# A change to a kernel

A Trainium2 kernel in raw Bass. Each change is traced through the code before it is run; then its result is given, and at the end why.

## The inputs

The reference program's inputs, by name, type and shape:

~~~text
L0_attn_x: float32 [8, 1024, 512]
L0_attn_time_decay: float32 [512]
L0_attn_time_first: float32 [512]
L0_attn_time_mix_k: float32 [1, 1, 512]
L0_attn_time_mix_v: float32 [1, 1, 512]
L0_attn_time_mix_r: float32 [1, 1, 512]
L0_attn_Wk: float32 [512, 512]
L0_attn_Wv: float32 [512, 512]
L0_attn_Wr: float32 [512, 512]
L0_attn_Wo: float32 [512, 512]
L0_ffn_scores: float32 [2048, 8]
L0_ffn_expert_weights: float32 [2048, 2]
L0_ffn_top_experts: int32 [2048, 2]
L0_ffn_w1: float32 [512, 4096]
L0_ffn_w2: float32 [4096, 512]
L0_c: float32 [8, 512]
L0_wmod: float32 [512, 3072]
~~~

## The kernel

This version passes the check below. Parts that the changes do not touch are left out, as marked.

~~~python
from contextlib import ExitStack
import concourse.bass as bass
from concourse import mybir
P = 128
F32 = mybir.dt.float32
F32R = mybir.dt.float32r
ALU = mybir.AluOpType
ACT = mybir.ActivationFunctionType
EPS = 1e-5
LN_EXP_SET = 6
NEG_HUGE = -1e38
GATE_FLOOR = 0.25
B, T, C = 8, 1024, 512
CT = C // P
ST = 512
TT_ = ST // P
STEPS = B * T // ST
NTOK = 2048
PIECES = NTOK // (2 * P)
FT = 4
FH = 4096
GROUPS = FH // (FT * P)
CHUNKS = NTOK // ST
TOKT = NTOK // P
MK, MV, MR, MO = range(4)
SCALE1, SHIFT1, SCALE2, SHIFT2 = range(4)
def setup(nc, io, per, scratch):
    with ExitStack() as ctx:
        def sb(name, shape, dt=F32):
            return ctx.enter_context(nc.sbuf_tensor(name, shape, dt))
        def sem(name):
            return ctx.enter_context(nc.semaphore(name))
        wraw = sb("wraw", [P, 4, CT, C])
        wmod = sb("wmod", [P, CT, 6 * C])
        c_in = sb("c_in", [B, C])
        c_exp = sb("c_exp", [B, C])
        chan_rows = sb("chan_rows", [5 * CT, P])
        c_den = sb("c_den", [B, C])
        c_rec = sb("c_rec", [B, C])
        c_silu = sb("c_silu", [B, C])
        siluT = sb("siluT", [P, CT, B])
        g_sign = sb("g_sign", [B, 2, C])
        g_neg = sb("g_neg", [B, 2, C])
        g_abs = sb("g_abs", [B, 2, C])
        g_min = sb("g_min", [B, 2, C])
        g_row = sb("g_row", [B, 2, C])
        wt_ps = ctx.enter_context(nc.psum_tensor("wt_ps", [P, 2, C], F32))
        chan_ps = ctx.enter_context(nc.psum_tensor("chan_ps", [P, C], F32))
        st_ps = ctx.enter_context(nc.psum_tensor("st_ps", [P, C], F32))
        mod_ps = ctx.enter_context(nc.psum_tensor("mod_ps", [P, 4, CT, B], F32))
        gate_ps = ctx.enter_context(nc.psum_tensor("gate_ps", [P, 2, C], F32))
        w_loaded = [sem(f"w_loaded{m}") for m in range(4)]
        wmod_loaded = sem("wmod_loaded")
        c_loaded = sem("c_loaded")
        chan_loaded = sem("chan_loaded")
        chan_in_psum = sem("chan_in_psum")
        chan_ready = sem("chan_ready")
        ident_zero = sem("ident_zero")
        ident_ready = sem("ident_ready")
        wt_in_psum = sem("wt_in_psum")
        wt_ready = sem("wt_ready")
        c_exp_ready = sem("c_exp_ready")
        silu_step = sem("silu_step")
        silu_in_psum = sem("silu_in_psum")
        siluT_ready = sem("siluT_ready")
        mod_in_psum = sem("mod_in_psum")
        gate_in_psum = sem("gate_in_psum")
        gate_step = sem("gate_step")
        gates_stored = sem("gates_stored")
        decay_ready = sem("decay_ready")
        const_ready = sem("const_ready")
        block = ctx.enter_context(nc.Block())
        @block.sync
        def _(sp):
            sp.dma_start(c_in[:], io["c"]).then_inc(c_loaded, 16)
            for m, name in enumerate(("Wk", "Wv", "Wr", "Wo")):
                sp.dma_start(wraw[:, m], io[name].rearrange("(t p) c -> p t c", p=P)).then_inc(w_loaded[m], 16)
            sp.wait_ge(gate_step, 5)
            sp.dma_start(scratch["gates"].rearrange("g b c -> b g c"), g_row[:]).then_inc(gates_stored, 16)
            sp.wait_ge(gates_stored, 16)
        @block.gpsimd
        def _(pool):
            pool.memset(per["ident"][:], 0.0).then_inc(ident_zero, 1)
            pool.memset(per["eps"][:], EPS).then_inc(const_ready, 1)
            pool.wait_ge(ident_zero, 1)
            pool.affine_select(out=per["ident"][:], in_=per["ident"][:], compare_op=ALU.not_equal, fill=1.0, base=0,
                               pattern=[[-1, P]], channel_multiplier=1).then_inc(ident_ready, 1)
        @block.scalar
        def _(act):
            act.dma_start(wmod[:], io["wmod"].rearrange("(k p) n -> p k n", p=P)).then_inc(wmod_loaded, 16)
            for i, name in enumerate(("mix_k", "mix_v", "mix_r", "decay", "first")):
                act.dma_start(chan_rows[i * CT:(i + 1) * CT, :], io[name].rearrange("(c p) -> c p", p=P)
                              ).then_inc(chan_loaded, 16)
            act.add_instruction(mybir.InstLoadActFuncSet(name=nc.get_next_instruction_name(),
                                                         act_func_set_id=LN_EXP_SET, ins=[], outs=[]))
            act.wait_ge(c_loaded, 16)
            act.activation(c_exp[:], c_in[:], ACT.Exp, scale=-1.0).then_inc(c_exp_ready, 1)
            act.wait_ge(chan_ready, 1)
            act.activation(per["neg_w"][:], per["chan"][:, 3, :], ACT.Exp).then_inc(decay_ready, 1)
            for n in range(0, 16, 2):
                act.wait_ge(wt_in_psum, n + 1)
                act.activation(per["wT"][:, n // CT, n % CT, :], wt_ps[:, n % 2, :], ACT.Copy).then_inc(wt_ready, 1)
        @block.tensor
        def _(pe):
            pe.wait_ge(ident_ready, 1)
            pe.wait_ge(chan_loaded, 80)
            nc.tensor.transpose(chan_ps[:, 0:5 * CT], chan_rows[:], per["ident"][0:5 * CT, 0:5 * CT]
                                ).then_inc(chan_in_psum, 1)
            pe.wait_ge(silu_step, 3)
            for k in range(CT):
                last = nc.tensor.transpose(st_ps[:, k * B:(k + 1) * B], c_silu[:, k * P:(k + 1) * P],
                                           per["ident"][0:B, 0:B])
            last.then_inc(silu_in_psum, 1)
            n = 0
            for m in range(4):
                pe.wait_ge(w_loaded[m], 16)
                for c in range(CT):
                    if n >= 2:
                        pe.wait_ge(wt_ready if n % 2 == 0 else per["wt_ready_v"], (n - 2) // 2 + 1)
                    for t in range(CT):
                        last = nc.tensor.transpose(wt_ps[:, n % 2, t * P:(t + 1) * P],
                                                   wraw[:, m, t, c * P:(c + 1) * P], per["ident"][:])
                    last.then_inc(wt_in_psum, 1)
                    n += 1
            pe.wait_ge(wmod_loaded, 16)
            pe.wait_ge(siluT_ready, 1)
            for q, col in ((SCALE1, 1), (SHIFT1, 0), (SCALE2, 4), (SHIFT2, 3)):
                for c in range(CT):
                    for k in range(CT):
                        last = nc.tensor.matmul(mod_ps[:, q, c, :],
                                                wmod[:, k, col * C + c * P:col * C + (c + 1) * P],
                                                siluT[:, k, :], start=(k == 0), stop=(k == CT - 1))
            last.then_inc(mod_in_psum, 1)
            for g, col in ((0, 2), (1, 5)):
                for k in range(CT):
                    last = nc.tensor.matmul(gate_ps[0:B, g, :], siluT[:, k, :], wmod[:, k, col * C:(col + 1) * C],
                                            start=(k == 0), stop=(k == CT - 1))
            last.then_inc(gate_in_psum, 1)
        @block.vector
        def _(dve):
            dve.wait_ge(c_exp_ready, 1)
            nc.vector.tensor_scalar(c_den[:], c_exp[:], 1.0, None, ALU.add).then_inc(silu_step, 1)
            dve.wait_ge(silu_step, 1)
            nc.vector.reciprocal(c_rec[:], c_den[:]).then_inc(silu_step, 1)
            dve.wait_ge(silu_step, 2)
            nc.vector.tensor_tensor(c_silu[:], c_in[:], c_rec[:], ALU.mult).then_inc(silu_step, 1)
            dve.wait_ge(silu_in_psum, 1)
            nc.vector.tensor_copy(siluT[:], st_ps[:, 0:CT * B].rearrange("p (k b) -> p k b", b=B)
                                  ).then_inc(siluT_ready, 1)
            dve.wait_ge(chan_in_psum, 1)
            nc.vector.tensor_copy(per["chan"][:], chan_ps[:, 0:5 * CT].rearrange("p (i c) -> p i c", c=CT)
                                  ).then_inc(chan_ready, 1)
            dve.wait_ge(chan_ready, 1)
            nc.vector.tensor_scalar(per["one_less_mix"][:], per["chan"][:, 0:3, :], -1.0, 1.0, ALU.mult, ALU.add
                                    ).then_inc(const_ready, 1)
            nc.vector.tensor_scalar(per["neg_u"][:], per["chan"][:, 4, :], -1.0, None, ALU.mult
                                    ).then_inc(const_ready, 1)
            dve.wait_ge(decay_ready, 1)
            nc.vector.tensor_scalar(per["w"][:], per["neg_w"][:], -1.0, None, ALU.mult).then_inc(const_ready, 1)
            for n in range(1, 16, 2):
                dve.wait_ge(wt_in_psum, n + 1)
                nc.vector.tensor_copy(per["wT"][:, n // CT, n % CT, :], wt_ps[:, n % 2, :]
                                      ).then_inc(per["wt_ready_v"], 1)
            dve.wait_ge(mod_in_psum, 1)
            for q in range(4):
                nc.vector.tensor_scalar(per["modT"][:, :, q, :].rearrange("p b c -> p c b"), mod_ps[:, q, :, :],
                                        1.0 if q in (SCALE1, SCALE2) else 0.0, None, ALU.add).then_inc(const_ready, 1)
            dve.wait_ge(gate_in_psum, 1)
            gate = gate_ps[0:B, :, :]
            nc.vector.tensor_scalar(g_sign[:], gate, 0.0, 2.0, ALU.is_ge, ALU.mult).then_inc(gate_step, 1)
            nc.vector.tensor_scalar(g_neg[:], gate, -1.0, None, ALU.mult).then_inc(gate_step, 1)
            dve.wait_ge(gate_step, 2)
            nc.vector.tensor_tensor(g_abs[:], gate, g_neg[:], ALU.max).then_inc(gate_step, 1)
            dve.wait_ge(gate_step, 3)
            nc.vector.tensor_scalar(g_min[:], g_abs[:], GATE_FLOOR, None, ALU.max).then_inc(gate_step, 1)
            dve.wait_ge(gate_step, 4)
            nc.vector.scalar_tensor_tensor(out=g_row[:], in0=g_sign[:], scalar=1.0, in1=g_min[:],
                                           op0=ALU.subtract, op1=ALU.mult).then_inc(gate_step, 1)
def attention(nc, io, per, scratch, out):
    with ExitStack() as ctx:
        def sb(name, shape, dt=F32):
            return ctx.enter_context(nc.sbuf_tensor(name, shape, dt))
        def sem(name):
            return ctx.enter_context(nc.semaphore(name))
        xin = sb("xin", [P, 2, TT_, C])
        xres = sb("xres", [P, TT_, C])
        gate = sb("gate", [P, C])
# ... lines 188 to 192 left out
        mod = sb("mod", [P, 4, CT])
        hT = sb("hT", [P, CT, ST + 1])
        mix = sb("mix", [P, 2, 3, CT, ST])
        state = sb("state", [P, 2, 3, 2, ST + 1])
        kb = sb("kb", [P, 2, 2, ST])
        vb = sb("vb", [P, 2, 2, ST])
        mb = sb("mb", [P, 2, 2, ST])
        eb = sb("eb", [P, 2, 2, ST])
        kp = sb("kp", [P, 2, ST])
        ha = sb("ha", [P, 2, ST])
        e1 = sb("e1", [P, 2, ST])
        ga = sb("ga", [P, 2, ST])
        gb = sb("gb", [P, 2, ST])
        yT = sb("yT", [P, 2, CT, ST])
        proj = [ctx.enter_context(nc.psum_tensor(f"proj{m}", [P, 2, ST], F32)) for m in range(3)]
        misc = ctx.enter_context(nc.psum_tensor("misc", [P, 2, ST], F32))
        x_loaded = [sem("x_loaded0"), sem("x_loaded1")]
# ... lines 210 to 221 left out
        hT_ready = sem("hT_ready")
# ... lines 223 to 259 left out
        block = ctx.enter_context(nc.Block())
        def over_batches(eng, batch):
            batch(0, first=True, last=False)
            with eng.Fori(1, B - 1) as b:
                batch(b, first=False, last=False)
            batch(B - 1, first=False, last=True)
        @block.sync
        def _(sp):
            def load_x(b, h):
                s = b * 2 + h
                sp.dma_start(xin[:, h], x_rows[bass.ds(s, 1)].rearrange("o p t c -> (o p) t c")
                             ).then_inc(x_loaded[h], 16)
            def residual(b, h, step, wait_stored):
                if wait_stored:
                    sp.wait_ge(out_stored, step * 16)
                sp.dma_start(xres[:], x_rows[bass.ds(step, 1)].rearrange("o p t c -> (o p) t c")
                             ).then_inc(xres_loaded, 16)
                if h == 0:
                    if wait_stored:
                        sp.wait_ge(gated_ready, step * 4)
                    sp.dma_start(gate[:], scratch["gates"][0, bass.ds(b, 1), :].to_broadcast([P, C])
                                 ).then_inc(gate_loaded, 16)
                sp.wait_ge(res_ready, step * 4 + 4)
                sp.dma_start(out_rows[bass.ds(step, 1)].rearrange("o p t c -> (o p) t c"), xres[:]
                             ).then_inc(out_stored, 16)
            load_x(0, 0)
            load_x(0, 1)
            def batch(b, first, last):
                for h in range(2):
                    s = b * 2 + h
                    if not last:
                        sp.wait_ge(xnT_in_psum, s * 4 + 4)
                        load_x(b + 1, h)
                    if not (first and h == 0):
                        if h == 0:
                            residual(b - 1, 1, s - 1, True)
                        else:
                            residual(b, 0, s - 1, not first)
            over_batches(sp, batch)
            residual(B - 1, 1, STEPS - 1, True)
            sp.wait_ge(out_stored, STEPS * 16)
        @block.scalar
        def _(act):
            def rstd_of(s):
                act.wait_ge(mv_ready, s * 4 + 4)
                nc.scalar.activation(lnv[:], mv[:, :, 1], ACT.Ln, bias=per["eps"][:, 0:1]).then_inc(lnv_ready, 1)
                act.wait_ge(lnv_ready, s + 1)
                nc.scalar.activation(rstd[:], lnv[:], ACT.Exp, scale=-0.5).then_inc(rstd_ready, 1)
            def normalise(s, h):
                act.wait_ge(nmr_ready, s + 1)
                for t in range(TT_):
                    nc.scalar.activation(xin[:, h, t], xin[:, h, t], ACT.Identity, bias=nmr[:, t:t + 1],
                                         scale=rstd[:, t:t + 1]).then_inc(xn_ready, 1)
            def modulate(s, h, b, first_step):
                act.wait_ge(mod_ready, b + 1)
                act.wait_ge(shift_ready, s + 1)
                if not first_step:
                    act.wait_ge(mix_ready, s * 12)
                for c in range(CT):
                    act.wait_ge(xnT_in_psum, s * 4 + c + 1)
                    nc.scalar.activation(hT[:, c, 1:ST + 1], misc[:, c % 2], ACT.Identity,
                                         bias=mod[:, SHIFT1, c:c + 1], scale=mod[:, SCALE1, c:c + 1]
                                         ).then_inc(hT_ready, 1)
            def mixprods(s, h, m, wait_free):
                if wait_free:
                    act.wait_ge(in_psum[m], s * 2 - 2)
                for c in range(CT):
                    if m == 0:
                        act.wait_ge(hT_ready, s * 4 + c + 1)
                    nc.scalar.activation(mix[:, h, m, c], hT[:, c, 1:ST + 1], ACT.Copy,
                                         scale=per["chan"][:, m, c:c + 1]).then_inc(mixprod_ready, 1)
            def evacuate_kv(u, q, m, old):
                act.wait_ge(in_psum[m], u + 1)
                if old:
                    if m == 0:
                        act.wait_ge(kp_ready, u - 1)
                    else:
                        act.wait_ge(n2_ready, u - 1)
                nc.scalar.activation((kb if m == 0 else vb)[:, q], proj[m][:], ACT.Copy
                                     ).then_inc(k_ready if m == 0 else v_ready, 1)
# ... lines 340 to 372 left out
            def inverse(u):
                act.wait_ge(logm_ready, u + 1)
                nc.scalar.activation(ga[:], ga[:], ACT.Exp, scale=-1.0).then_inc(inv_ready, 1)
            rstd_of(0)
            normalise(0, 0)
            modulate(0, 0, 0, True)
            for m in range(3):
                mixprods(0, 0, m, False)
            rstd_of(1)
            normalise(1, 1)
            for m in range(2):
                evacuate_kv(0, 0, m, False)
            evacuate_r(0, 0, False)
            def batch(b, first, last):
                for h in range(2):
                    s = b * 2 + h
                    u = b * 4 + 2 * h
                    ahead = not (last and h == 1)
                    nb = b + h
                    behind = not (first and h == 0)
                    exponentials(u, 0)
                    if not last:
                        rstd_of(s + 2)
                    if ahead:
                        modulate(s + 1, 1 - h, nb, False)
                        mixprods(s + 1, 1 - h, 0, behind)
                    evacuate_kv(u + 1, 1, 0, behind)
                    evacuate_kv(u + 1, 1, 1, behind)
                    log_den(u)
                    if ahead:
                        mixprods(s + 1, 1 - h, 1, behind)
                    inverse(u)
                    if ahead:
                        mixprods(s + 1, 1 - h, 2, behind)
                    evacuate_r(u + 1, 1, behind)
                    if not last:
                        normalise(s + 2, h)
                    exponentials(u + 1, 1)
                    if ahead:
                        evacuate_kv(u + 2, 0, 0, True)
                        evacuate_kv(u + 2, 0, 1, True)
                    log_den(u + 1)
                    inverse(u + 1)
                    if ahead:
                        evacuate_r(u + 2, 0, True)
            over_batches(act, batch)
        @block.tensor
        def _(pe):
            def transposes(s, h, cs, old):
                pe.wait_ge(xn_ready, s * 4 + 4)
                for c in cs:
                    if c >= 2:
                        pe.wait_ge(hT_ready, s * 4 + c - 1)
                    elif old:
                        pe.wait_ge(res_ready, s * 4 - 9 + c)
                    for t in range(TT_):
                        last = nc.tensor.transpose(misc[:, c % 2, t * P:(t + 1) * P], xin[:, h, t, c * P:(c + 1) * P],
                                                   per["ident"][:])
                    last.then_inc(xnT_in_psum, 1)
            def project(s, h, p, u, ms, old):
                for m in ms:
                    pe.wait_ge(mix_ready, s * 12 + 4 * m + 4)
                    if old:
                        pe.wait_ge((k_ready, v_ready, absr_ready)[m], u)
                    for i in range(2):
                        d = 2 * p + i
                        for c in range(CT):
                            last = nc.tensor.matmul(proj[m][:, i], per["wT"][:, m, c, d * P:(d + 1) * P],
                                                    mix[:, h, m, c], start=(c == 0), stop=(c == CT - 1))
                    last.then_inc(in_psum[m], 1)
            def out_project(s, h, ahead):
                pe.wait_ge(y_ready, s * 2 + 2)
                for t in range(TT_):
                    if t >= 2:
                        pe.wait_ge(res_ready, s * 4 + t - 1)
                    elif ahead:
                        pe.wait_ge(hT_ready, s * 4 + 8 + t + 3)
                    else:
                        pe.wait_ge(res_ready, s * 4 - 1 + t)
                    for c in range(CT):
                        last = nc.tensor.matmul(misc[:, t % 2], yT[:, h, c, t * P:(t + 1) * P], per["wT"][:, MO, c, :],
                                                start=(c == 0), stop=(c == CT - 1))
                    last.then_inc(o_in_psum, 1)
            transposes(0, 0, range(CT), False)
            project(0, 0, 0, 0, range(3), False)
            def batch(b, first, last):
                for h in range(2):
                    s = b * 2 + h
                    u = b * 4 + 2 * h
                    ahead = not (last and h == 1)
                    if ahead:
                        if first:
                            pe.wait_ge(hT_ready, s * 4 + 4)
                        transposes(s + 1, 1 - h, range(0, 2), not first)
                    project(s, h, 1, u + 1, range(0, 1), True)
                    if ahead:
                        transposes(s + 1, 1 - h, range(2, 4), not first)
                    project(s, h, 1, u + 1, range(1, 3), True)
                    if not (first and h == 0):
                        out_project(s - 1, 1 - h, ahead)
                    if ahead:
                        project(s + 1, 1 - h, 0, u + 2, range(3), True)
            over_batches(pe, batch)
            out_project(STEPS - 1, 1, False)
        @block.vector
        def _(dve):
            def stats(s, h, x_count, old):
                dve.wait_ge(x_loaded[h], x_count)
                if old:
                    dve.wait_ge(xn_ready, s * 4)
                for t in range(TT_):
                    nc.vector.bn_stats(bn6[:, t], xin[:, h, t]).then_inc(bn_ready, 1)
            def aggregate():
                for t in range(TT_):
                    nc.vector.bn_aggr(mv[:, t], bn6[:, t]).then_inc(mv_ready, 1)
            def neg_mean_rstd(s):
                dve.wait_ge(mv_ready, s * 4 + 4)
                dve.wait_ge(rstd_ready, s + 1)
                nc.vector.scalar_tensor_tensor(out=nmr[:], in0=mv[:, :, 0], scalar=-1.0, in1=rstd[:],
                                               op0=ALU.mult, op1=ALU.mult).then_inc(nmr_ready, 1)
            def shift(s, h, first_step, stats_after):
                if not first_step:
                    dve.wait_ge(mix_ready, s * 12)
                if stats_after is not None:
                    dve.wait_ge(bn_ready, stats_after * 4 + 4)
                if h == 0:
                    nc.vector.memset(hT[:, :, 0], 0.0).then_inc(shift_ready, 1)
                else:
                    dve.wait_ge(hT_ready, s * 4)
                    nc.vector.tensor_copy(hT[:, :, 0], hT[:, :, ST]).then_inc(shift_ready, 1)
            def batch_mod(b, wait_free):
                if wait_free:
                    dve.wait_ge(hT_ready, b * 8)
                nc.vector.tensor_copy(mod[:], per["modT"][:, bass.ds(b, 1), :, :].rearrange("p o q c -> p (o q) c")
                                      ).then_inc(mod_ready, 1)
            def add_shifted(s, h, m):
                for c in range(CT):
                    if m == 0 and c == 0:
                        dve.wait_ge(shift_ready, s + 1)
                    dve.wait_ge(mixprod_ready, s * 12 + 4 * m + c + 1)
                    nc.vector.scalar_tensor_tensor(out=mix[:, h, m, c], in0=hT[:, c, 0:ST],
                                                   scalar=per["one_less_mix"][:, m, c:c + 1], in1=mix[:, h, m, c],
                                                   op0=ALU.mult, op1=ALU.add).then_inc(mix_ready, 1)
# ... lines 516 to 571 left out
            def residual(step, b, ts):
                for t in ts:
                    if t == 0:
                        dve.wait_ge(gate_loaded, b * 16 + 16)
                    dve.wait_ge(o_in_psum, step * 4 + t + 1)
                    nc.vector.tensor_tensor(misc[:, t % 2], misc[:, t % 2], gate[:], ALU.mult).then_inc(gated_ready, 1)
                    dve.wait_ge(gated_ready, step * 4 + t + 1)
                    dve.wait_ge(xres_loaded, step * 16 + 16)
                    nc.vector.tensor_tensor(xres[:, t], misc[:, t % 2], xres[:, t], ALU.add).then_inc(res_ready, 1)
            batch_mod(0, False)
            stats(0, 0, 16, False)
# ... lines 583 to 585 left out
            stats(1, 1, 16, True)
            dve.wait_ge(bn_ready, 8)
            aggregate()
            for m in range(3):
                add_shifted(0, 0, m)
            neg_mean_rstd(1)
            running_max(0, 0, 0, 0)
            def batch(b, first, last):
# ... lines 594 to 631 left out
def ffn(nc, io, per, out):
    with ExitStack() as ctx:
        def sb(name, shape, dt=F32):
            return ctx.enter_context(nc.sbuf_tensor(name, shape, dt))
        def sem(name):
            return ctx.enter_context(nc.semaphore(name))
# ... lines 638 to 643 left out
        wraw = sb("ffn_wraw", [P, CT, C])
# ... lines 645 to 655 left out
        gate = h_raw
        up = ctx.enter_context(nc.psum_tensor("up", [P, FT, ST], F32))
        down = ctx.enter_context(nc.psum_tensor("down", [P, TT_, C], F32))
# ... lines 659 to 690 left out
        block = ctx.enter_context(nc.Block())
        JOBS = 2 * CHUNKS
        TURNS = GROUPS // 2
# ... lines 694 to 785 left out
        def _(pool):
            for c in range(CHUNKS):
                pool.wait_ge(xnT_in_psum, 4 * c + 4)
                pool.memset(y[:, 4 * c:4 * c + 4], 0.0).then_inc(zero_ready, 1)
# ... lines 790 to 903 left out
def adaln_rwkv_ffn(nc, io, out):
    with ExitStack() as ctx:
        def sb(name, shape, dt=F32):
            return ctx.enter_context(nc.sbuf_tensor(name, shape, dt))
        scratch = {"gates": nc.dram_tensor("gates", (2, B, C), F32, kind="Internal").ap()}
        per = {
            "ident": sb("ident", [P, P]),
            "eps": sb("eps", [P, 1]),
            "chan": sb("chan", [P, 5, CT]),
            "one_less_mix": sb("one_less_mix", [P, 3, CT]),
            "neg_w": sb("neg_w", [P, CT]),
            "w": sb("w", [P, CT]),
            "neg_u": sb("neg_u", [P, CT]),
            "modT": sb("modT", [P, B, 4, CT]),
            "gates": scratch["gates"],
            "wt_ready_v": ctx.enter_context(nc.semaphore("wt_ready_v")),
        }
        with ExitStack() as attention_only:
            per["wT"] = attention_only.enter_context(nc.sbuf_tensor("wT", [P, 4, CT, C], F32))
            setup(nc, io, per, scratch)
            attention(nc, io, per, scratch, out)
        ffn(nc, io, per, out)
_INS = {
# ... lines 927 to 931 left out
def kernel(**inputs):
# ... lines 933 to 936 left out
    nc = _bacc.Bacc("TRN2", target_bir_lowering=False, num_devices=1)
    arrays, io = {}, {}
    for name, short in _INS.items():
# ... lines 940 to 945 left out
        io[short] = nc.dram_tensor(f"in_{short}", a.shape, _mybir.dt.from_np(a.dtype), kind="ExternalInput").ap()
    out = nc.dram_tensor("out_0", (B * T, C), _mybir.dt.float32, kind="ExternalOutput").ap()
# ... lines 948 to 951 left out
~~~

## The check

Each version is built for the chip and then run in the instruction-level simulator with its race detector on. The run must end, and the outputs must be finite and agree with the reference within bounds. A version can fail by a data race, a semaphore race, a deadlock, NaN or inf, wrong values, a read of memory that it has not written, or a refusal by the build. The simulator fills memory that was never written with NaN and refuses most reads of bytes that still belong to an earlier tile. The race detector takes semaphore waits and drains, with what follows from them, as order. Queue order serves between TensorE's matmuls and transposes, except in the row-tile case below; on another engine it does not order a compute instruction's write after an earlier compute instruction's read, whatever the distance. It also counts as data races, when nothing orders them, two engines on one PSUM bank and 32-partition quadrant, reads included; two matmuls from different row tiles of one tiling mode into one bank and quadrant; and two Pool instructions in which different Q7 cores both read or both write the same 16 partitions, the cores being counted from each operand's start partition. A wait on an engine's compute instruction covers its earlier compute instructions. Most reads of SBUF or PSUM bytes last written under another tensor's name are refused, padding included.

## Change 1, to the kernel above

~~~diff
--- before.py
+++ after.py
@@ -24,158 +24,6 @@
 TOKT = NTOK // P
 MK, MV, MR, MO = range(4)
 SCALE1, SHIFT1, SCALE2, SHIFT2 = range(4)
-def setup(nc, io, per, scratch):
-    with ExitStack() as ctx:
-        def sb(name, shape, dt=F32):
-            return ctx.enter_context(nc.sbuf_tensor(name, shape, dt))
-        def sem(name):
-            return ctx.enter_context(nc.semaphore(name))
-        wraw = sb("wraw", [P, 4, CT, C])
-        wmod = sb("wmod", [P, CT, 6 * C])
-        c_in = sb("c_in", [B, C])
-        c_exp = sb("c_exp", [B, C])
-        chan_rows = sb("chan_rows", [5 * CT, P])
-        c_den = sb("c_den", [B, C])
-        c_rec = sb("c_rec", [B, C])
-        c_silu = sb("c_silu", [B, C])
-        siluT = sb("siluT", [P, CT, B])
-        g_sign = sb("g_sign", [B, 2, C])
-        g_neg = sb("g_neg", [B, 2, C])
-        g_abs = sb("g_abs", [B, 2, C])
-        g_min = sb("g_min", [B, 2, C])
-        g_row = sb("g_row", [B, 2, C])
-        wt_ps = ctx.enter_context(nc.psum_tensor("wt_ps", [P, 2, C], F32))
-        chan_ps = ctx.enter_context(nc.psum_tensor("chan_ps", [P, C], F32))
-        st_ps = ctx.enter_context(nc.psum_tensor("st_ps", [P, C], F32))
-        mod_ps = ctx.enter_context(nc.psum_tensor("mod_ps", [P, 4, CT, B], F32))
-        gate_ps = ctx.enter_context(nc.psum_tensor("gate_ps", [P, 2, C], F32))
-        w_loaded = [sem(f"w_loaded{m}") for m in range(4)]
-        wmod_loaded = sem("wmod_loaded")
-        c_loaded = sem("c_loaded")
-        chan_loaded = sem("chan_loaded")
-        chan_in_psum = sem("chan_in_psum")
-        chan_ready = sem("chan_ready")
-        ident_zero = sem("ident_zero")
-        ident_ready = sem("ident_ready")
-        wt_in_psum = sem("wt_in_psum")
-        wt_ready = sem("wt_ready")
-        c_exp_ready = sem("c_exp_ready")
-        silu_step = sem("silu_step")
-        silu_in_psum = sem("silu_in_psum")
-        siluT_ready = sem("siluT_ready")
-        mod_in_psum = sem("mod_in_psum")
-        gate_in_psum = sem("gate_in_psum")
-        gate_step = sem("gate_step")
-        gates_stored = sem("gates_stored")
-        decay_ready = sem("decay_ready")
-        const_ready = sem("const_ready")
-        block = ctx.enter_context(nc.Block())
-        @block.sync
-        def _(sp):
-            sp.dma_start(c_in[:], io["c"]).then_inc(c_loaded, 16)
-            for m, name in enumerate(("Wk", "Wv", "Wr", "Wo")):
-                sp.dma_start(wraw[:, m], io[name].rearrange("(t p) c -> p t c", p=P)).then_inc(w_loaded[m], 16)
-            sp.wait_ge(gate_step, 5)
-            sp.dma_start(scratch["gates"].rearrange("g b c -> b g c"), g_row[:]).then_inc(gates_stored, 16)
-            sp.wait_ge(gates_stored, 16)
-        @block.gpsimd
-        def _(pool):
-            pool.memset(per["ident"][:], 0.0).then_inc(ident_zero, 1)
-            pool.memset(per["eps"][:], EPS).then_inc(const_ready, 1)
-            pool.wait_ge(ident_zero, 1)
-            pool.affine_select(out=per["ident"][:], in_=per["ident"][:], compare_op=ALU.not_equal, fill=1.0, base=0,
-                               pattern=[[-1, P]], channel_multiplier=1).then_inc(ident_ready, 1)
-        @block.scalar
-        def _(act):
-            act.dma_start(wmod[:], io["wmod"].rearrange("(k p) n -> p k n", p=P)).then_inc(wmod_loaded, 16)
-            for i, name in enumerate(("mix_k", "mix_v", "mix_r", "decay", "first")):
-                act.dma_start(chan_rows[i * CT:(i + 1) * CT, :], io[name].rearrange("(c p) -> c p", p=P)
-                              ).then_inc(chan_loaded, 16)
-            act.add_instruction(mybir.InstLoadActFuncSet(name=nc.get_next_instruction_name(),
-                                                         act_func_set_id=LN_EXP_SET, ins=[], outs=[]))
-            act.wait_ge(c_loaded, 16)
-            act.activation(c_exp[:], c_in[:], ACT.Exp, scale=-1.0).then_inc(c_exp_ready, 1)
-            act.wait_ge(chan_ready, 1)
-            act.activation(per["neg_w"][:], per["chan"][:, 3, :], ACT.Exp).then_inc(decay_ready, 1)
-            for n in range(0, 16, 2):
-                act.wait_ge(wt_in_psum, n + 1)
-                act.activation(per["wT"][:, n // CT, n % CT, :], wt_ps[:, n % 2, :], ACT.Copy).then_inc(wt_ready, 1)
-        @block.tensor
-        def _(pe):
-            pe.wait_ge(ident_ready, 1)
-            pe.wait_ge(chan_loaded, 80)
-            nc.tensor.transpose(chan_ps[:, 0:5 * CT], chan_rows[:], per["ident"][0:5 * CT, 0:5 * CT]
-                                ).then_inc(chan_in_psum, 1)
-            pe.wait_ge(silu_step, 3)
-            for k in range(CT):
-                last = nc.tensor.transpose(st_ps[:, k * B:(k + 1) * B], c_silu[:, k * P:(k + 1) * P],
-                                           per["ident"][0:B, 0:B])
-            last.then_inc(silu_in_psum, 1)
-            n = 0
-            for m in range(4):
-                pe.wait_ge(w_loaded[m], 16)
-                for c in range(CT):
-                    if n >= 2:
-                        pe.wait_ge(wt_ready if n % 2 == 0 else per["wt_ready_v"], (n - 2) // 2 + 1)
-                    for t in range(CT):
-                        last = nc.tensor.transpose(wt_ps[:, n % 2, t * P:(t + 1) * P],
-                                                   wraw[:, m, t, c * P:(c + 1) * P], per["ident"][:])
-                    last.then_inc(wt_in_psum, 1)
-                    n += 1
-            pe.wait_ge(wmod_loaded, 16)
-            pe.wait_ge(siluT_ready, 1)
-            for q, col in ((SCALE1, 1), (SHIFT1, 0), (SCALE2, 4), (SHIFT2, 3)):
-                for c in range(CT):
-                    for k in range(CT):
-                        last = nc.tensor.matmul(mod_ps[:, q, c, :],
-                                                wmod[:, k, col * C + c * P:col * C + (c + 1) * P],
-                                                siluT[:, k, :], start=(k == 0), stop=(k == CT - 1))
-            last.then_inc(mod_in_psum, 1)
-            for g, col in ((0, 2), (1, 5)):
-                for k in range(CT):
-                    last = nc.tensor.matmul(gate_ps[0:B, g, :], siluT[:, k, :], wmod[:, k, col * C:(col + 1) * C],
-                                            start=(k == 0), stop=(k == CT - 1))
-            last.then_inc(gate_in_psum, 1)
-        @block.vector
-        def _(dve):
-            dve.wait_ge(c_exp_ready, 1)
-            nc.vector.tensor_scalar(c_den[:], c_exp[:], 1.0, None, ALU.add).then_inc(silu_step, 1)
-            dve.wait_ge(silu_step, 1)
-            nc.vector.reciprocal(c_rec[:], c_den[:]).then_inc(silu_step, 1)
-            dve.wait_ge(silu_step, 2)
-            nc.vector.tensor_tensor(c_silu[:], c_in[:], c_rec[:], ALU.mult).then_inc(silu_step, 1)
-            dve.wait_ge(silu_in_psum, 1)
-            nc.vector.tensor_copy(siluT[:], st_ps[:, 0:CT * B].rearrange("p (k b) -> p k b", b=B)
-                                  ).then_inc(siluT_ready, 1)
-            dve.wait_ge(chan_in_psum, 1)
-            nc.vector.tensor_copy(per["chan"][:], chan_ps[:, 0:5 * CT].rearrange("p (i c) -> p i c", c=CT)
-                                  ).then_inc(chan_ready, 1)
-            dve.wait_ge(chan_ready, 1)
-            nc.vector.tensor_scalar(per["one_less_mix"][:], per["chan"][:, 0:3, :], -1.0, 1.0, ALU.mult, ALU.add
-                                    ).then_inc(const_ready, 1)
-            nc.vector.tensor_scalar(per["neg_u"][:], per["chan"][:, 4, :], -1.0, None, ALU.mult
-                                    ).then_inc(const_ready, 1)
-            dve.wait_ge(decay_ready, 1)
-            nc.vector.tensor_scalar(per["w"][:], per["neg_w"][:], -1.0, None, ALU.mult).then_inc(const_ready, 1)
-            for n in range(1, 16, 2):
-                dve.wait_ge(wt_in_psum, n + 1)
-                nc.vector.tensor_copy(per["wT"][:, n // CT, n % CT, :], wt_ps[:, n % 2, :]
-                                      ).then_inc(per["wt_ready_v"], 1)
-            dve.wait_ge(mod_in_psum, 1)
-            for q in range(4):
-                nc.vector.tensor_scalar(per["modT"][:, :, q, :].rearrange("p b c -> p c b"), mod_ps[:, q, :, :],
-                                        1.0 if q in (SCALE1, SCALE2) else 0.0, None, ALU.add).then_inc(const_ready, 1)
-            dve.wait_ge(gate_in_psum, 1)
-            gate = gate_ps[0:B, :, :]
-            nc.vector.tensor_scalar(g_sign[:], gate, 0.0, 2.0, ALU.is_ge, ALU.mult).then_inc(gate_step, 1)
-            nc.vector.tensor_scalar(g_neg[:], gate, -1.0, None, ALU.mult).then_inc(gate_step, 1)
-            dve.wait_ge(gate_step, 2)
-            nc.vector.tensor_tensor(g_abs[:], gate, g_neg[:], ALU.max).then_inc(gate_step, 1)
-            dve.wait_ge(gate_step, 3)
-            nc.vector.tensor_scalar(g_min[:], g_abs[:], GATE_FLOOR, None, ALU.max).then_inc(gate_step, 1)
-            dve.wait_ge(gate_step, 4)
-            nc.vector.scalar_tensor_tensor(out=g_row[:], in0=g_sign[:], scalar=1.0, in1=g_min[:],
-                                           op0=ALU.subtract, op1=ALU.mult).then_inc(gate_step, 1)
 def attention(nc, io, per, scratch, out):
     with ExitStack() as ctx:
         def sb(name, shape, dt=F32):
@@ -206,6 +54,54 @@
         yT = sb("yT", [P, 2, CT, ST])
         proj = [ctx.enter_context(nc.psum_tensor(f"proj{m}", [P, 2, ST], F32)) for m in range(3)]
         misc = ctx.enter_context(nc.psum_tensor("misc", [P, 2, ST], F32))
+        c_in = gate[0:B, :]
+        chan_rows = e1[0:5 * CT, 0, 0:P]
+        w_raw = [t[:].rearrange("p a b c -> p (a b) c") for t in (kb, vb, mb, eb)]
+        spare = mix[:, 1].rearrange("p m c t -> p (m c t)")
+        wmod1 = spare[:, 0:2 * CT * C].rearrange("p (k n) -> p k n", k=CT)
+        wmod_ga = spare[:, 2 * CT * C:3 * CT * C].rearrange("p (k n) -> p k n", k=CT)
+        wmod2 = yT[:].rearrange("p h c t -> p (h c t)").rearrange("p (k n) -> p k n", k=CT)
+        wmod_gb = xres
+        gate_rows = xres[0:B, 0:2, :]
+        siluT = sb("siluT", [P, CT, B])
+        silu_exp = sb("silu_exp", [P, CT, B])
+        silu_den = sb("silu_den", [P, CT, B])
+        silu_rec = sb("silu_rec", [P, CT, B])
+        g_work = sb("g_work", [P, 6, 2, CT, B])
+        chan_ps = misc[:, 0, 0:5 * CT]
+        cT_ps = misc[:, 1, 0:CT * B].rearrange("p (k b) -> p k b", k=CT)
+        mod1_ps = proj[1][:, 1, 0:2 * CT * B].rearrange("p (q c b) -> p q c b", q=2, c=CT)
+        mod2_ps = misc[:, 0, 0:2 * CT * B].rearrange("p (q c b) -> p q c b", q=2, c=CT)
+        gT_ps = misc[:, 0, 64:64 + 2 * CT * B].rearrange("p (g c b) -> p g c b", g=2, c=CT)
+        c_loaded = sem("c_loaded")
+        chan_loaded = sem("chan_loaded")
+        w_loaded = [sem(f"w_loaded{m}") for m in range(4)]
+        wmod1_loaded = sem("wmod1_loaded")
+        wmod_ga_loaded = sem("wmod_ga_loaded")
+        wmod2_loaded = sem("wmod2_loaded")
+        wmod_gb_loaded = sem("wmod_gb_loaded")
+        ident_zero = sem("ident_zero")
+        ident_ready = sem("ident_ready")
+        eps_ready = sem("eps_ready")
+        chan_in_psum = sem("chan_in_psum")
+        chan_ready = sem("chan_ready")
+        const_ready = sem("const_ready")
+        decay_ready = sem("decay_ready")
+        cT_in_psum = sem("cT_in_psum")
+        c_exp_ready = sem("c_exp_ready")
+        silu_step = sem("silu_step")
+        mod1_in_psum = sem("mod1_in_psum")
+        mod1_ready = sem("mod1_ready")
+        mod2_in_psum = sem("mod2_in_psum")
+        g_floor = sem("g_floor")
+        g_step = sem("g_step")
+        mod2_ready = sem("mod2_ready")
+        gate_rows_in_psum = sem("gate_rows_in_psum")
+        gate_rows_ready = sem("gate_rows_ready")
+        gates_stored = sem("gates_stored")
+        wt_in_psum = sem("wt_in_psum")
+        wt_even = sem("wt_even")
+        wt_odd = sem("wt_odd")
         x_loaded = [sem("x_loaded0"), sem("x_loaded1")]
         xres_loaded = sem("xres_loaded")
         gate_loaded = sem("gate_loaded")
@@ -282,8 +178,22 @@
                 sp.wait_ge(res_ready, step * 4 + 4)
                 sp.dma_start(out_rows[bass.ds(step, 1)].rearrange("o p t c -> (o p) t c"), xres[:]
                              ).then_inc(out_stored, 16)
+            sp.dma_start(c_in, io["c"]).then_inc(c_loaded, 16)
+            for i, name in enumerate(("mix_k", "mix_v", "mix_r", "decay", "first")):
+                sp.dma_start(chan_rows[i * CT:(i + 1) * CT, :], io[name].rearrange("(c p) -> c p", p=P)
+                             ).then_inc(chan_loaded, 16)
             load_x(0, 0)
+            wmod_rows = io["wmod"].rearrange("(k p) n -> p k n", p=P)
+            sp.dma_start(wmod1, wmod_rows[:, :, 0:2 * C]).then_inc(wmod1_loaded, 16)
+            for m, name in enumerate(("Wk", "Wv", "Wr", "Wo")):
+                sp.dma_start(w_raw[m], io[name].rearrange("(t p) c -> p t c", p=P)).then_inc(w_loaded[m], 16)
             load_x(0, 1)
+            sp.dma_start(wmod_ga, wmod_rows[:, :, 2 * C:3 * C]).then_inc(wmod_ga_loaded, 16)
+            sp.dma_start(wmod2, wmod_rows[:, :, 3 * C:5 * C]).then_inc(wmod2_loaded, 16)
+            sp.dma_start(wmod_gb[:], wmod_rows[:, :, 5 * C:6 * C]).then_inc(wmod_gb_loaded, 16)
+            sp.wait_ge(gate_rows_ready, 2)
+            sp.dma_start(scratch["gates"].rearrange("g b c -> b g c"), gate_rows).then_inc(gates_stored, 16)
+            sp.wait_ge(gates_stored, 16)
             def batch(b, first, last):
                 for h in range(2):
                     s = b * 2 + h
@@ -298,8 +208,19 @@
             over_batches(sp, batch)
             residual(B - 1, 1, STEPS - 1, True)
             sp.wait_ge(out_stored, STEPS * 16)
+        @block.gpsimd
+        def _(pool):
+            pool.memset(per["ident"][:], 0.0).then_inc(ident_zero, 1)
+            pool.memset(per["eps"][:], EPS).then_inc(eps_ready, 1)
+            pool.wait_ge(ident_zero, 1)
+            pool.affine_select(out=per["ident"][:], in_=per["ident"][:], compare_op=ALU.not_equal, fill=1.0, base=0,
+                               pattern=[[-1, P]], channel_multiplier=1).then_inc(ident_ready, 1)
         @block.scalar
         def _(act):
+            def transposed_weights(m):
+                for c in range(0, CT, 2):
+                    act.wait_ge(wt_in_psum, 4 * m + c + 1)
+                    nc.scalar.activation(per["wT"][:, m, c, :], proj[2][:, 0], ACT.Copy).then_inc(wt_even, 1)
             def rstd_of(s):
                 act.wait_ge(mv_ready, s * 4 + 4)
                 nc.scalar.activation(lnv[:], mv[:, :, 1], ACT.Ln, bias=per["eps"][:, 0:1]).then_inc(lnv_ready, 1)
@@ -373,15 +294,27 @@
             def inverse(u):
                 act.wait_ge(logm_ready, u + 1)
                 nc.scalar.activation(ga[:], ga[:], ACT.Exp, scale=-1.0).then_inc(inv_ready, 1)
+            act.add_instruction(mybir.InstLoadActFuncSet(name=nc.get_next_instruction_name(),
+                                                         act_func_set_id=LN_EXP_SET, ins=[], outs=[]))
+            act.wait_ge(cT_in_psum, 1)
+            nc.scalar.activation(silu_exp[:], cT_ps, ACT.Exp, scale=-1.0).then_inc(c_exp_ready, 1)
+            act.wait_ge(chan_ready, 1)
+            nc.scalar.activation(per["neg_w"][:], per["chan"][:, 3, :], ACT.Exp).then_inc(decay_ready, 1)
+            act.wait_ge(eps_ready, 1)
             rstd_of(0)
             normalise(0, 0)
             modulate(0, 0, 0, True)
-            for m in range(3):
-                mixprods(0, 0, m, False)
+            mixprods(0, 0, 0, False)
+            transposed_weights(0)
+            transposed_weights(1)
+            mixprods(0, 0, 1, False)
+            transposed_weights(2)
+            mixprods(0, 0, 2, False)
+            transposed_weights(3)
+            for m in range(2):
+                evacuate_kv(0, 0, m, False)
             rstd_of(1)
             normalise(1, 1)
-            for m in range(2):
-                evacuate_kv(0, 0, m, False)
             evacuate_r(0, 0, False)
             def batch(b, first, last):
                 for h in range(2):
@@ -395,6 +328,8 @@
                         rstd_of(s + 2)
                     if ahead:
                         modulate(s + 1, 1 - h, nb, False)
+                        if not behind:
+                            act.wait_ge(mod2_in_psum, 1)
                         mixprods(s + 1, 1 - h, 0, behind)
                     evacuate_kv(u + 1, 1, 0, behind)
                     evacuate_kv(u + 1, 1, 1, behind)
@@ -453,8 +388,62 @@
                         last = nc.tensor.matmul(misc[:, t % 2], yT[:, h, c, t * P:(t + 1) * P], per["wT"][:, MO, c, :],
                                                 start=(c == 0), stop=(c == CT - 1))
                     last.then_inc(o_in_psum, 1)
+            def transpose_weights(m):
+                pe.wait_ge(w_loaded[m], 16)
+                for c in range(CT):
+                    if m or c >= 2:
+                        pe.wait_ge((wt_even, wt_odd)[c % 2], 2 * m + c // 2)
+                    for t in range(CT):
+                        last = nc.tensor.transpose(proj[2][:, c % 2, t * P:(t + 1) * P],
+                                                   w_raw[m][:, t, c * P:(c + 1) * P], per["ident"][:])
+                    last.then_inc(wt_in_psum, 1)
+            def modulation(dest, w, col):
+                for c in range(CT):
+                    for k in range(CT):
+                        last = nc.tensor.matmul(dest[:, c, :], w[:, k, col * C + c * P:col * C + (c + 1) * P],
+                                                siluT[:, k, :], start=(k == 0), stop=(k == CT - 1))
+                return last
+            pe.wait_ge(ident_ready, 1)
+            pe.wait_ge(chan_loaded, 80)
+            nc.tensor.transpose(chan_ps, chan_rows, per["ident"][0:5 * CT, 0:5 * CT]).then_inc(chan_in_psum, 1)
+            pe.wait_ge(c_loaded, 16)
+            for k in range(CT):
+                last = nc.tensor.transpose(cT_ps[:, k, :], c_in[:, k * P:(k + 1) * P], per["ident"][0:B, 0:B])
+            last.then_inc(cT_in_psum, 1)
+            pe.wait_ge(silu_step, 3)
+            pe.wait_ge(wmod1_loaded, 16)
+            modulation(mod1_ps[:, SCALE1], wmod1, 1)
+            modulation(mod1_ps[:, SHIFT1], wmod1, 0).then_inc(mod1_in_psum, 1)
+            pe.wait_ge(chan_ready, 1)
             transposes(0, 0, range(CT), False)
-            project(0, 0, 0, 0, range(3), False)
+            transpose_weights(MK)
+            transpose_weights(MV)
+            pe.wait_ge(wt_even, 2)
+            pe.wait_ge(wt_odd, 2)
+            project(0, 0, 0, 0, range(0, 1), False)
+            transpose_weights(MR)
+            pe.wait_ge(mod1_ready, 2)
+            project(0, 0, 0, 0, range(1, 2), False)
+            transpose_weights(MO)
+            pe.wait_ge(wt_even, 8)
+            pe.wait_ge(wt_odd, 8)
+            project(0, 0, 0, 0, range(2, 3), False)
+            pe.wait_ge(hT_ready, 4)
+            pe.wait_ge(wmod_ga_loaded, 16)
+            modulation(gT_ps[:, 0], wmod_ga, 0)
+            pe.wait_ge(wmod2_loaded, 16)
+            modulation(mod2_ps[:, SCALE2 - 2], wmod2, 1)
+            modulation(mod2_ps[:, SHIFT2 - 2], wmod2, 0)
+            pe.wait_ge(wmod_gb_loaded, 16)
+            modulation(gT_ps[:, 1], wmod_gb, 0).then_inc(mod2_in_psum, 1)
+            pe.wait_ge(g_step, 5)
+            pe.wait_ge(mod2_ready, 2)
+            for g in range(2):
+                for c in range(CT):
+                    last = nc.tensor.transpose(misc[0:B, 1 - g, c * P:(c + 1) * P], g_work[:, 5, g, c, :],
+                                               per["ident"][:])
+            last.then_inc(gate_rows_in_psum, 1)
+            pe.wait_ge(gate_rows_ready, 2)
             def batch(b, first, last):
                 for h in range(2):
                     s = b * 2 + h
@@ -464,10 +453,10 @@
                         if first:
                             pe.wait_ge(hT_ready, s * 4 + 4)
                         transposes(s + 1, 1 - h, range(0, 2), not first)
-                    project(s, h, 1, u + 1, range(0, 1), True)
+                    project(s, h, 1, u + 1, range(0, 2), True)
                     if ahead:
                         transposes(s + 1, 1 - h, range(2, 4), not first)
-                    project(s, h, 1, u + 1, range(1, 3), True)
+                    project(s, h, 1, u + 1, range(2, 3), True)
                     if not (first and h == 0):
                         out_project(s - 1, 1 - h, ahead)
                     if ahead:
@@ -578,18 +567,67 @@
                     dve.wait_ge(gated_ready, step * 4 + t + 1)
                     dve.wait_ge(xres_loaded, step * 16 + 16)
                     nc.vector.tensor_tensor(xres[:, t], misc[:, t % 2], xres[:, t], ALU.add).then_inc(res_ready, 1)
-            batch_mod(0, False)
+            def transposed_weights(m):
+                for c in range(1, CT, 2):
+                    dve.wait_ge(wt_in_psum, 4 * m + c + 1)
+                    nc.vector.tensor_copy(per["wT"][:, m, c, :], proj[2][:, 1]).then_inc(wt_odd, 1)
+            def modulation_rows(ps, first_row, done):
+                for q in range(2):
+                    nc.vector.tensor_scalar(per["modT"][:, :, first_row + q, :].rearrange("p b c -> p c b"), ps[:, q],
+                                            1.0 - q, None, ALU.add).then_inc(done, 1)
+            dve.wait_ge(chan_in_psum, 1)
+            nc.vector.tensor_copy(per["chan"][:].rearrange("p i c -> p (i c)"), chan_ps).then_inc(chan_ready, 1)
+            dve.wait_ge(c_exp_ready, 1)
+            nc.vector.tensor_scalar(silu_den[:], silu_exp[:], 1.0, None, ALU.add).then_inc(silu_step, 1)
+            dve.wait_ge(silu_step, 1)
+            nc.vector.reciprocal(silu_rec[:], silu_den[:]).then_inc(silu_step, 1)
+            dve.wait_ge(silu_step, 2)
+            nc.vector.tensor_tensor(siluT[:], cT_ps, silu_rec[:], ALU.mult).then_inc(silu_step, 1)
+            dve.wait_ge(chan_ready, 1)
+            nc.vector.tensor_scalar(per["one_less_mix"][:], per["chan"][:, 0:3, :], -1.0, 1.0, ALU.mult, ALU.add
+                                    ).then_inc(const_ready, 1)
+            nc.vector.tensor_scalar(per["neg_u"][:], per["chan"][:, 4, :], -1.0, None, ALU.mult
+                                    ).then_inc(const_ready, 1)
+            dve.wait_ge(decay_ready, 1)
+            nc.vector.tensor_scalar(per["w"][:], per["neg_w"][:], -1.0, None, ALU.mult).then_inc(const_ready, 1)
             stats(0, 0, 16, False)
             shift(0, 0, True, 0)
             aggregate()
             neg_mean_rstd(0)
+            dve.wait_ge(mod1_in_psum, 1)
+            modulation_rows(mod1_ps, SCALE1, mod1_ready)
+            dve.wait_ge(mod1_ready, 2)
+            batch_mod(0, False)
+            dve.wait_ge(const_ready, 3)
+            add_shifted(0, 0, 0)
+            transposed_weights(0)
+            transposed_weights(1)
+            add_shifted(0, 0, 1)
+            transposed_weights(2)
+            add_shifted(0, 0, 2)
+            transposed_weights(3)
             stats(1, 1, 16, True)
             dve.wait_ge(bn_ready, 8)
             aggregate()
-            for m in range(3):
-                add_shifted(0, 0, m)
             neg_mean_rstd(1)
             running_max(0, 0, 0, 0)
+            dve.wait_ge(mod2_in_psum, 1)
+            g = [g_work[:, i] for i in range(6)]
+            modulation_rows(mod2_ps, SCALE2, mod2_ready)
+            nc.vector.tensor_copy(g[0], gT_ps).then_inc(g_step, 1)
+            dve.wait_ge(g_step, 1)
+            nc.vector.tensor_scalar(g[1], g[0], -1.0, None, ALU.mult).then_inc(g_step, 1)
+            nc.vector.tensor_scalar(g[2], g[0], 0.0, 2.0, ALU.is_ge, ALU.mult).then_inc(g_step, 1)
+            dve.wait_ge(g_step, 3)
+            nc.vector.tensor_tensor(g[3], g[0], g[1], ALU.max).then_inc(g_step, 1)
+            dve.wait_ge(g_step, 4)
+            nc.vector.tensor_scalar(g[4], g[3], GATE_FLOOR, None, ALU.max).then_inc(g_floor, 1)
+            dve.wait_ge(g_floor, 1)
+            nc.vector.scalar_tensor_tensor(out=g[5], in0=g[2], scalar=1.0, in1=g[4], op0=ALU.subtract, op1=ALU.mult
+                                           ).then_inc(g_step, 1)
+            dve.wait_ge(gate_rows_in_psum, 1)
+            for i in range(2):
+                nc.vector.tensor_copy(gate_rows[:, i], misc[0:B, 1 - i, :]).then_inc(gate_rows_ready, 1)
             def batch(b, first, last):
                 for h in range(2):
                     s = b * 2 + h
@@ -916,11 +954,9 @@
             "neg_u": sb("neg_u", [P, CT]),
             "modT": sb("modT", [P, B, 4, CT]),
             "gates": scratch["gates"],
-            "wt_ready_v": ctx.enter_context(nc.semaphore("wt_ready_v")),
         }
         with ExitStack() as attention_only:
             per["wT"] = attention_only.enter_context(nc.sbuf_tensor("wT", [P, 4, CT, C], F32))
-            setup(nc, io, per, scratch)
             attention(nc, io, per, scratch, out)
         ffn(nc, io, per, out)
 _INS = {
@@ -934,7 +970,7 @@
     import concourse.bacc as _bacc
     from concourse import mybir as _mybir
     from concourse.bass_utils import run_bass_kernel_spmd as _run
-    nc = _bacc.Bacc("TRN2", target_bir_lowering=False, num_devices=1)
+    nc = _bacc.Bacc("TRN2", target_bir_lowering=False, num_devices=1, dynamic_dma_scratch_size=1024)
     arrays, io = {}, {}
     for name, short in _INS.items():
         a = _np.ascontiguousarray(inputs[name])
~~~

### Trace

1. The hunks, in order.
- `setup` is removed, with its PSUM tensors, semaphores, block and end-of-block join.
- New views in `attention`: `c_in` in `gate`, `chan_rows` in `e1`, `w_raw` in `kb, vb, mb, eb`, `wmod1` and `wmod_ga` in `mix[:, 1]`, `wmod2` in `yT`, `wmod_gb` and `gate_rows` in `xres`. PSUM views lie in `misc` and `proj[1]`. New small tensors are `siluT`, `silu_*` and `g_work`; new semaphores are added.
- SP: loads of `c`, channel rows, weights and wmod parts, and a store of the gates.
- Pool: identity and eps move here.
- ACT: `transposed_weights`, silu exp and decay exp, a new prologue order, and one wait on `mod2_in_psum`.
- PE: prologue with weight transposes in `proj[2]`, modulation, gate transposes; in `batch`, `project` is split 0–1 / 2 instead of 0 / 1–2.
- DVE: prologue with silu, constants, modulation rows and gates; `batch_mod(0, False)` moves.
- `wt_ready_v` goes, and the DMA scratch becomes 1024.

2. View shapes. `mix[:, 1]` holds 3·4·512 = 6144 elements: `wmod1` takes 0–4095 as [4, 1024], `wmod_ga` takes 4096–6143 as [4, 512]. `yT` holds 4096, matching [4, 1024]. `kb` becomes [P, 4, 512]. The views keep their tensors' names, so no foreign-name read arises from them.

3. PSUM starts. `chan_ps` is `misc` bank 0, `cT_ps` bank 1. ACT reads `cT_ps`, then `c_exp_ready`; DVE waits for that before its `cT_ps` multiply. PE's `transposes(0, 0, ...)` comes after `pe.wait_ge(silu_step, 3)` and `pe.wait_ge(chan_ready, 1)`, so both banks are free. The Trainium skill's PSUM page makes any two-engine overlap on one bank and quadrant an error, reads included; the waits keep these accesses apart.

4. Weight transposes. `proj[2]` bank c%2 is reused after `(wt_even, wt_odd)[c % 2]` reaches 2m + c//2. For m=0, c=2 that is 1; m=1, c=0: 2; m=3, c=3: 7. Each is the count of the previous evacuation of that bank. `project` for K waits for 2 and 2; for V, the MR transposes waited for 4 and 4; for R, 8 and 8. `proj[2]` is empty of readers by then.

5. Could the prologue deadlock? PE's MK and MV transposes need only weights and evacuations. ACT reaches `transposed_weights(0)` after `mixprods` 0, DVE after `add_shifted` 0; neither needs the projections. `add_shifted` 1 needs `mixprod_ready` 8, which ACT gives after `transposed_weights(1)`. PE's V projection waits `mix_ready` 8 after issuing MR, which is then available to both evacuators. MO precedes the R projection likewise. No cycle.

6. Raw weights overwritten too early? `kb` is written after `in_psum[0]`, later than MK on PE. `mb` holds MR; it is written after `in_psum[2]`, later than MR and MO on PE. `vb` follows `in_psum[1]`. The writers of `eb` are not printed.

7. `wmod1` and `wmod_ga` against `mixprods(1, 1, ...)`: on the first trip ACT has `act.wait_ge(mod2_in_psum, 1)`, after the last modulation matmul. The spare half of `mix` is free at that count.

8. Statistics reordering. The second `aggregate()` overwrites `mv`. `stats(1, 1, 16, True)` waits `xn_ready` 4, which follows `nmr_ready`, hence the first `neg_mean_rstd`. ACT's `rstd_of(1)` waits `mv_ready` 8, after that. `lnv`, `rstd` and `nmr` are covered by the same chain.

9. Now the moved `batch_mod(0, False)`: who has written what it reads? The unchanged body is `nc.vector.tensor_copy(mod[:], per["modT"][:, bass.ds(b, 1), :, :].rearrange("p o q c -> p (o q) c"))`. `mod` is `[P, 4, CT]`, so the copy reads rows q = 0, 1, 2 and 3 of batch 0, 16 elements per partition.
Ahead of it stands `modulation_rows(mod1_ps, SCALE1, mod1_ready)`, whose loop `for q in range(2)` writes `first_row + q` = rows 0 and 1 only.

10. Could rows 2 and 3 have been written elsewhere earlier? The other printed writer is `modulation_rows(mod2_ps, SCALE2, mod2_ready)`, later in the same DVE stream, after `running_max(0, 0, 0, 0)` and `dve.wait_ge(mod2_in_psum, 1)`. In the old version `setup` wrote all four rows in `for q in range(4)` before the attention block began; that was removed.
PE's second modulation also waits `hT_ready` 4, whose ACT `modulate` waits `mod_ready` 1, the increment of this very copy. So rows 2 and 3 cannot be written before the copy on any schedule. `modT` is a kernel-wide tensor with no earlier writer, and no memset precedes. Eight of the 16 elements per partition are never-written memory, filled with NaN.

11. Does it matter that `modulate` uses only `SCALE1` and `SHIFT1`? The copied rows 2 and 3 of `mod` have no printed consumer, so outputs need not carry the NaN; but the copy itself reads the unwritten bytes, which the check counts as a failure. `wait_ge(mod1_ready, 2)` closes only the first half.

12. Remaining places. Gate chain: `g_step` reaches 1 by the copy, 3 by the two scalars, 4 by the max, `g_floor` 1, then 5; PE waits 5 and `mod2_ready` 2 before reusing `misc` bank 0. Transposes of [128, 8] into `misc[0:B, ...]` are legal. `gate_rows` overwrites `xres` after `mod2_in_psum`, so after the `wmod_gb` matmuls. SP waits `gates_stored` before residuals reload `xres` and `gate`. In `batch`, V projection moving earlier waits `v_ready` u, met by the previous evacuation. Space: new tensors add about 3 KiB per partition, while scratch shrinks; the total cannot be formed, as lines are left out.

13. Weighing. One fault stands: the four-row copy at `batch_mod(0)` when only two rows exist, certain on every schedule and met early. No data race, deadlock or illegal operand was found ahead of it. The forecast is a refused read of never-written `modT` memory; a report naming the NaN instead is the nearest alternative.

Verdict before the run: it reads memory that it has not written, or goes out of bounds (chance of passing: 8 in 100).

### Result

The version read memory that it had not written, or went out of bounds.

~~~text
RuntimeError: Attempt to read data for sbuf tensor modT (id: 13) accessed memory that's partially uninitialized
~~~

## Trying a fix

Steps 9 and 10 found this fault. The message's partially uninitialized `modT` is batch 0 with rows 0 and 1 written and rows 2 and 3 not. Narrowing the copy suffices, because `modulate` is the only printed reader of `mod` and takes only `SCALE1` and `SHIFT1`.

~~~diff
--- before.py
+++ after.py
@@ -493,5 +493,6 @@
                 if wait_free:
                     dve.wait_ge(hT_ready, b * 8)
-                nc.vector.tensor_copy(mod[:], per["modT"][:, bass.ds(b, 1), :, :].rearrange("p o q c -> p (o q) c")
+                nc.vector.tensor_copy(mod[:, 0:2, :],
+                                      per["modT"][:, bass.ds(b, 1), :, :].rearrange("p o q c -> p (o q) c")[:, 0:2, :]
                                       ).then_inc(mod_ready, 1)
             def add_shifted(s, h, m):
~~~

The copy now reads only rows 0 and 1, which `wait_ge(mod1_ready, 2)` covers, and still raises `mod_ready` once per batch. No space or count changes. Slicing a view that was rearranged after a register-held `bass.ds` is a small build risk. The larger risk is a hidden fault later in the reordered prologue or the left-out lines, for example among the raw weight views, though the printed waits appear to close those. Chance of passing: 82 in 100.

The patched version passed the check.

The run confirms the cause and the patch, in the simulator; the patched version was not run on a chip. The patch cures the fault: the copy reads two written rows, and no wait is added or moved. It gives up nothing of the change. `mod` keeps its four rows, of which the last two are now never written, so the pass shows that no left-out line reads them. The slice of the rearranged view also built.

## Why change 1 failed

The check refuses a copy's read of SBUF bytes that were never written, whether or not anything uses the values. A copy of a whole slice therefore needs every row of it written first.

Before the change, the same four-row copy was safe: `setup` wrote all four rows in `for q in range(4)`, in a block that ended before attention's began.

On a chip the extra rows would carry stale bytes into elements that nothing reads, so by the code only the checker objects (not run on a chip).

The trace in hindsight. The forecast before the first run was right, and by the true cause. Steps 9 and 10 decided it: four rows copied, two written, and the second pair impossible before the copy.

Step 12 is false in "new tensors add about 3 KiB per partition". `siluT` and the three `silu_*` tensors take 128 bytes each, 512 together; `g_work` takes 1536; the sum is 2048 bytes, 2 KiB.

Step 6 left `eb` open because its writers are not printed, and step 12 left the space total open. The patched version keeps the `eb` code and passes, which settles the first for the simulator. The failing version was itself built and ran as far as the `modT` read, so its tensors fit, and the patched version changes no tensor's size. Step 11 could speak only of printed consumers of rows 2 and 3; the pass with those rows of `mod` unwritten settles the left-out lines too.

To carry over. When a change splits the writing of one tensor into an early and a late part, check that every read ordered before the late part, whole-slice copies above all, takes only bytes already written, even if the rest has no consumer.
